# A change to a kernel

A Trainium2 kernel in raw Bass. Each change is traced through the code before it is run; then its result is given, and at the end why.

## The inputs

From the reference program:

~~~python
kernel_name = 'mk_adaln_ffn_d1_seqx_r8_6b32dc'
~~~

The reference program's inputs, by name, type and shape:

~~~text
x: float32 [4, 256, 256]
itok_B_0_15: int32 [4]
L0_cond_W: float32 [16, 256, 256]
L0_cond_b: float32 [16, 256]
L0_ffn_gate_w: float32 [256, 8]
L0_ffn_sw1: float32 [256, 352]
L0_ffn_sw2: float32 [352, 256]
L0_ffn_sw3: float32 [256, 352]
L0_ffn_rw1: float32 [8, 256, 176]
L0_ffn_rw2: float32 [8, 176, 256]
L0_ffn_rw3: float32 [8, 256, 176]
~~~

## The kernel

This version passes the check below. Parts that the changes do not touch are left out, as marked.

~~~python
from contextlib import ExitStack
import concourse.bass as bass
from concourse import mybir
F32 = mybir.dt.float32
F32R = mybir.dt.float32r
BF16 = mybir.dt.bfloat16
I32 = mybir.dt.int32
U32 = mybir.dt.uint32
FP16 = mybir.dt.float16
ALU = mybir.AluOpType
ACT = mybir.ActivationFunctionType
AX = mybir.AxisListType
P = 128
WARM_BEFORE_X = 13
WARM_BEFORE_CONDITION = 3
WARM_BEFORE_ROWS = 6
def adaln_moe_ffn(nc, x, ids, cond_w, cond_b, gate_w, sw1, sw2, sw3, rw1, rw2, rw3, out):
    B, S, D = x.shape
    E, _, F = rw1.shape
    FS = sw1.shape[1]
    KD = D // P
    TOK = B * S
    JS = S // P
    NT = TOK // P
    TOPK = 2
    HALVES = 2
    HT = TOK // HALVES
    BH = B // HALVES
    M0 = FS % P
    NSH = -(-FS // P)
    FH = F // 2
    F2 = 2 * F
    NE = cond_b.shape[0]
    NTILE = (TOPK * TOK + E * (P - 1)) // P
    PAD = TOPK * TOK
    FIRST_SPLIT = 5
    FIRST_DOWN = 11
    HI13, LO13, ROW = 0, KD * F2, 2 * KD * F2
    ROOM = TOK + P
    PER_WORD = 8
    NWORD = -(-NTILE // PER_WORD)
    assert KD == 2 and JS == 2 and HT == 512 and BH == 2 and NSH == 3 and E == 8 and NT == 8 and FH <= P
    NBH = 8
    NBY = 4
    GW = P + 2 * E
    rows_dram = nc.dram_tensor("rows_by_expert", [E * ROOM, D], F32, kind="Internal").ap()
    y_dram = nc.dram_tensor("expert_out_by_choice_and_token", [TOPK * TOK, D], F32, kind="Internal").ap()
    with ExitStack() as ctx:
        def sb(name, shape, dt=F32):
            return ctx.enter_context(nc.sbuf_tensor(name, shape, dt))
        def sem(name):
            return ctx.enter_context(nc.semaphore(name))
# ... lines 53 to 69 left out
        hT_area = sb("hT_area", [P, 2 * KD * TOK], F32R)
        hT_hi = hT_area[:, 0:KD * TOK].rearrange("p (k t) -> p k t", k=KD)
        hT_lo = hT_area[:, KD * TOK:2 * KD * TOK].rearrange("p (k t) -> p k t", k=KD)
        w2_hi = hT_area[0:FH, 0:E * 2 * D].rearrange("p (e c) -> p e c", e=E)
        h_area = sb("h_area", [P, NT * D])
# ... lines 75 to 79 left out
        w_all = sb("w_all", [P, E, ROW], F32R)
        sh2_raw = sb("sh2_raw", [P, NSH, D])
        raw2 = sb("raw2", [FH, E, 2, D])
        gT_hi = [sb(f"gT_hi{i}", [FH, 2 * P], F32R) for i in range(2)]
        gT_lo = [sb(f"gT_lo{i}", [FH, 2 * P], F32R) for i in range(2)]
        raw2_rows = raw2[:, :, :, :].rearrange("p e c d -> p e (c d)")
        gT_f32 = [sb(f"gT_f32_{i}", [FH, 2 * P]) for i in range(2)]
        sh_raw = sb("sh_raw", [P, 2 * KD, FS])
        sh_area = sb("sh_area", [P, E * 2 * D], F32R)
        sh_hi, sh_lo = [sh_area[:, n * 2 * KD * FS:(n + 1) * 2 * KD * FS].rearrange("p (k f) -> p k f", k=2 * KD)
                        for n in range(2)]
        w2_lo = sh_area[0:FH, :].rearrange("p (e c) -> p e c", e=E)
        gate_raw = sb("gate_raw", [P, KD, E])
        turn_and_gate = sb("turn_and_gate", [P, P + 2 * GW], F32R)
        ids_bc = sb("ids_bc", [NE, B], ids.dtype)
        expert_no = sb("expert_no", [NE, 1], I32)
        one_hot = sb("one_hot", [NE, B])
        biasT = sb("biasT", [P, KD, B])
        ident = sb("ident", [P, P])
        before = sb("before", [P, P], BF16)
        tile_no = sb("tile_no", [P, NWORD * PER_WORD], I32)
        choice_and_token = sb("choice_and_token", [P, TOPK * NT], I32)
        row_no = sb("row_no", [P, P], FP16)
        room_start = sb("room_start", [P, E], I32)
        base_int = sb("base_int", [1, 2 * JS * E], I32)
        base_row = sb("base_row", [1, 2 * JS * E], BF16)
        place_of = sb("place_of", [1, NWORD, PER_WORD])
        zeros = sb("zeros", [P, E + 1])
        logit = sb("logit", [P, NT, E])
        top8 = sb("top8", [P, NT, E])
        index8 = sb("index8", [P, NT, E], U32)
        chosen = sb("chosen", [P, TOPK, NT, E], BF16)
        both = sb("both", [P, NT + 1, E], BF16)
# ... lines 113 to 127 left out
        word_parts = sb("word_parts", [1, NWORD, PER_WORD])
        expert_words = sb("expert_words", [1, NWORD], I32)
        starts = sb("starts", [1, NWORD * PER_WORD], I32)
        expd = sb("expd", [P, NT, E + TOPK])
        exp_sum = sb("exp_sum", [P, NT])
        exp_inv = sb("exp_inv", [P, NT])
        weight = sb("weight", [P, NT, TOPK])
        bank = [ctx.enter_context(nc.psum_tensor(f"bank{i}", [P, 512], F32)) for i in range(8)]
        xT_ps = [bank[4], bank[5], bank[6], bank[7]]
        h_ps = [[bank[KD * b + m][:, 0:S] for m in range(KD)] for b in range(B)]
        bias_ps = bank[7]
        htok_ps = bank
        rank_ps = bank[0][:, 0:72].rearrange("p (t e) -> p t e", e=E)
        table_ps = bank[0][:, 72:72 + NTILE]
        scratch = bank[1]
        expert_ps = scratch[:, 0:E]
        tiles_ps = scratch[:, 16:16 + E + 1].bitcast(I32)
        tiles_to = scratch[:, 32:32 + E + 1]
        shift_step = scratch[0:1, 48:48 + E - 1]
        experts_past = scratch[0:1, 64:64 + NWORD * PER_WORD]
        start_sum = scratch[0:1, 96:96 + NWORD * PER_WORD]
        start_row = scratch[0:1, 128:128 + NWORD * PER_WORD]
        hsT_ps = [bank[4][:, 0:256], bank[5][:, 0:256]]
        gT_ps = [bank[0][0:FH, 0:256], bank[2][0:FH, 0:256]]
        up_ps = [bank[6][:, 0:F2], bank[7][:, 0:F2]]
        y_ps = [bank[1][:, 0:D], bank[3][:, 0:D]]
        sh_a = [bank[2], bank[4], bank[6]]
        sh_b = [bank[3], bank[5], bank[7]]
        y_acc = [[bank[1][:, 0:D], bank[5][:, D:2 * D]], [bank[4][:, 0:D], bank[4][:, D:2 * D]],
                 [bank[0][:, 0:D], bank[2][:, 0:D]], [bank[1][:, 0:D], bank[3][:, 0:D]]]
        x_in = [sem(f"x_in{b}") for b in range(B)]
        cw_in = [sem(f"cw_in{b}") for b in range(B)]
# ... lines 160 to 169 left out
        y_in = [sem(f"y_in{b}") for b in range(B)]
        out_stored = sem("out_stored")
        ident_ready = sem("ident_ready")
        consts_ready = sem("consts_ready")
        expert_no_ready = sem("expert_no_ready")
        dve_consts_ready = sem("dve_consts_ready")
        one_hot_ready = sem("one_hot_ready")
        xT_ready = sem("xT_ready")
        xT_f32_ready = [sem(f"xT_f32_ready{b}") for b in range(B)]
        bias_ps_ready = sem("bias_ps_ready")
        biasT_ready = sem("biasT_ready")
        h_ready = sem("h_ready")
        hT_hi_ready = sem("hT_hi_ready")
        hT_lo_ready = sem("hT_lo_ready")
        gate_hi_ready = sem("gate_hi_ready")
        gate_lo_ready = sem("gate_lo_ready")
        sh_hi_ready = sem("sh_hi_ready")
        sh_lo_pool = sem("sh_lo_pool")
        sh_lo_dve = sem("sh_lo_dve")
        htok_ready = sem("htok_ready")
        h_sb_ready = sem("h_sb_ready")
        logit_ready = sem("logit_ready")
        routing = sem("routing")
        both_ready = sem("both_ready")
        rank_ps_ready = sem("rank_ps_ready")
# ... lines 195 to 235 left out
        def condition_in(queue, engine, b):
            expert = engine.value_load(ids[0:1, b:b + 1], min_val=0, max_val=NE - 1)
            queue.dma_start(cw_raw[:, b].unsqueeze(1),
                            cond_w_tiled[bass.ds(expert, 1)].rearrange("e p k o -> p e k o")).then_inc(cw_in[b], 16)
        def shared_rows(c):
            return M0 if c == 0 else P
        def shared_cols(c):
            return slice(FS - M0, FS) if c == 0 else slice((c - 1) * P, c * P)
        groups = [(c, h) for c in range(NSH) for h in range(HALVES)]
        y_by_choice = y_dram.rearrange("(i b p j) d -> i b p (j d)", i=TOPK, b=B, j=JS)
        def read_rows(queue, i):
            for b in range(B):
                queue.dma_start(y_tok[:, b, i, :], y_by_choice[i, b]).then_inc(y_in[b], 16)
# ... lines 249 to 275 left out
            def load_tile(j, start):
                sp.dma_start(hs[j % NBH], rows_dram[bass.ds(start, P), :]).then_inc(rows_in[j % NBH], 16)
# ... lines 278 to 296 left out
        def _(pool):
            nc.gpsimd.memset(ident[:, :], 0.0).then_inc(ident_ready, 1)
            pool.dma_start(ids_bc[:, :], ids.to_broadcast([NE, B])).then_inc(ids_in, 16)
            nc.gpsimd.iota(expert_no[:, :], pattern=[[0, 1]], base=0, channel_multiplier=1).then_inc(expert_no_ready, 1)
            pool.wait_ge(ident_ready, 1)
            nc.gpsimd.affine_select(out=ident[:, :], in_=ident[:, :], compare_op=ALU.not_equal, fill=1.0,
                                    base=0, pattern=[[-1, P]], channel_multiplier=1).then_inc(ident_ready, 1)
            condition_in(pool, nc.gpsimd, 2)
            pool.wait_ge(ident_ready, 2)
            nc.gpsimd.tensor_copy(turn_and_gate[:, 0:P], ident[:, :])
            nc.gpsimd.tensor_copy(turn_and_gate[:, P + GW + 2 * E:], ident[:, :])
            nc.gpsimd.memset(turn_and_gate[:, GW:GW + P].bitcast(F32), 0.0).then_inc(ident_ready, 1)
            nc.gpsimd.memset(before[:, :], 1.0).then_inc(consts_ready, 1)
            nc.gpsimd.iota(row_int, pattern=[[1, P]], base=0, channel_multiplier=0).then_inc(consts_ready, 1)
# ... lines 311 to 321 left out
            def dispatch(b):
                pool.wait_ge(h_sb_ready, JS * (b + 1))
                pool.wait_ge(slot_ready, min(b, BH) + 1)
                for t in range(JS * b, JS * b + JS):
                    for i in range(TOPK):
                        nc.gpsimd.indirect_dma_start(
                            out=rows_dram, out_offset=bass.IndirectOffsetOnAxis(ap=slot[:, i, t:t + 1], axis=0),
                            in_=h_sb[:, t, :], in_offset=None).then_inc(dispatched, 16)
            dispatch(0)
            pool.wait_ge(sh_hi_ready, 1)
# ... lines 332 to 335 left out
            def scatter(j):
                if j < FIRST_DOWN:
                    pool.wait_ge(y_sb_ready, j + 1)
                else:
                    pool.wait_ge(late_y_ready, j - FIRST_DOWN + 1)
                nc.gpsimd.indirect_dma_start(
                    out=y_dram, out_offset=bass.IndirectOffsetOnAxis(ap=dest[:, j:j + 1], axis=0),
                    in_=y_sb[j % NBY], in_offset=None, bounds_check=PAD - 1, oob_is_err=False) \
                    .then_inc(scattered[j % NBY], 16)
            pool.wait_ge(dest_ready, 1)
# ... lines 346 to 348 left out
        def _(act):
            nc.scalar.preload_act_table(ACT.Exp)
            act.dma_start(x_sb[:, 0], x_tiled[0]).then_inc(x_in[0], 16)
            act.dma_start(x_sb[:, 1], x_tiled[1]).then_inc(x_in[1], 16)
            act.dma_start(gate_raw[:, :, :], gate_w.rearrange("(k p) e -> p k e", p=P)).then_inc(gate_in, 16)
            act.dma_start(bias_rows, cond_b).then_inc(bias_in, 16)
            condition_in(act, nc.scalar, 1)
            def xT_of(b):
                act.wait_ge(xT_ready, b + 1)
                nc.scalar.copy(xT_f32[b], xT_ps[b][:, :]).then_inc(xT_f32_ready[b], 1)
            def hT_hi_of(b, m):
                act.wait_ge(h_ready, KD * b + m + 1)
                if b == 0 and m == 0:
                    act.wait_ge(biasT_ready, 1)
                nc.scalar.activation(hT_hi[:, m, b * S:(b + 1) * S], h_ps[b][m], ACT.Identity,
                                     bias=biasT[:, m, b:b + 1]).then_inc(hT_hi_ready, 1)
            def sh_hi_of(c):
                cols = shared_cols(c)
                if c == 0:
                    act.wait_ge(sh_in, 16 * 2)
                nc.scalar.copy(sh_hi[:, :, cols], sh_raw[:, :, cols]).then_inc(sh_hi_ready, 1)
            def h_out_of(t):
                act.wait_ge(logit_ready, t + 1)
                nc.scalar.copy(h_sb[:, t, :].rearrange("p (k d) -> p k d", k=KD),
                               htok_ps[t][:, 0:KD * GW].rearrange("p (k d) -> p k d", k=KD)[:, :, 0:P]) \
                    .then_inc(h_sb_ready, 1)
            def shared_silu(g):
                c, h = groups[g]
                n = shared_rows(c)
                act.wait_ge(a_ready, g + 1)
                nc.scalar.activation(sil[0:n, c, h * HT:(h + 1) * HT], sh_a[g % 3][0:n, :], ACT.Silu) \
                    .then_inc(silu_ready, 1)
            xT_of(1)
            act.wait_ge(gate_in, 16)
            nc.scalar.copy(turn_and_gate[:, P:P + 2 * GW].rearrange("p (k c) -> p k c", k=KD)[:, :, 0:E],
                           gate_raw[:, :, :]).then_inc(gate_hi_ready, 1)
            hT_hi_of(0, 0)
            hT_hi_of(0, 1)
            xT_of(2)
            h_out_of(0)
            h_out_of(1)
            hT_hi_of(1, 0)
            hT_hi_of(1, 1)
            xT_of(3)
            hT_hi_of(2, 0)
            sh_hi_of(0)
            h_out_of(2)
            h_out_of(3)
            hT_hi_of(2, 1)
            hT_hi_of(3, 0)
            sh_hi_of(1)
            hT_hi_of(3, 1)
            sh_hi_of(2)
            for t in range(NT // 2, NT):
                h_out_of(t)
            act.wait_ge(shifted_ready, 1)
            nc.scalar.activation(expd[:, :, :], expd[:, :, :], ACT.Exp).then_inc(expd_ready, 1)
            nc.scalar.preload_act_table(ACT.Silu)
            def w13_hi_of(e):
                if e == 0:
                    act.wait_ge(raw13_in, 16 * 2 * KD * (E // 2))
                nc.scalar.copy(w_all[:, e, HI13:LO13], raw13_rows[:, e, :]).then_inc(w13_hi_ready, 1)
            for g in range(len(groups)):
                shared_silu(g)
# ... lines 413 to 418 left out
            def hsT_of(j):
                act.wait_ge(hsT_ps_ready, j + 1)
                nc.scalar.copy((hsT if j < FIRST_SPLIT else hsT_hi)[j % 2][:, :], hsT_ps[j % 2]).then_inc(hsT_ready, 1)
            def sil_of(j):
                act.wait_ge(up_ready, j + 1)
                nc.scalar.activation(gt[j % 2], up_ps[j % 2][:, 0:F], ACT.Silu).then_inc(sil_ready, 1)
            def gT_of(j):
                act.wait_ge(gT_ps_ready, j + 1)
                nc.scalar.copy((gT_f32 if j < FIRST_DOWN else gT_hi)[j % 2][:, :], gT_ps[j % 2]).then_inc(gT_ready, 1)
            def w2_hi_of(e):
                if e == 0:
                    act.wait_ge(raw2_in, 16 * 2)
                nc.scalar.copy(w2_hi[:, e, :], raw2_rows[:, e, :]).then_inc(w2_hi_ready, 1)
            def late_y_of(j):
                act.wait_ge(y_ps_ready, j + 1)
                act.wait_ge(scattered[j % NBY], 16 * (j // NBY))
                nc.scalar.copy(y_sb[j % NBY], y_ps[j % 2]).then_inc(late_y_ready, 1)
            hsT_of(0)
            for s in range(NTILE + 2):
# ... lines 438 to 447 left out
            for i in range(NBY):
                act.wait_ge(scattered[i], 16 * len(range(i, NTILE, NBY)))
            read_rows(act, 1)
        @block.vector
        def _(dve):
            for j in range(PER_WORD):
                nc.vector.memset(place_of[:, :, j:j + 1], float(E ** j))
            nc.vector.memset(both[:, NT, :], 0.0)
            nc.vector.memset(zeros[:, :], 0.0).then_inc(dve_consts_ready, 1)
            def lo_part(out_lo, value, hi):
                return nc.vector.tensor_tensor(out_lo, value, hi.bitcast(F32), ALU.subtract)
            def hT_lo_of(b, m):
                dve.wait_ge(hT_hi_ready, KD * b + m + 1)
                cols = slice(b * S, (b + 1) * S)
                nc.vector.scalar_tensor_tensor(
                    out=hT_lo[:, m, cols], in0=h_ps[b][m], scalar=biasT[:, m, b:b + 1],
                    in1=hT_hi[:, m, cols].bitcast(F32), op0=ALU.add, op1=ALU.subtract).then_inc(hT_lo_ready, 1)
            def shared_gate(g):
                c, h = groups[g]
                n = shared_rows(c)
                dve.wait_ge(silu_ready, g + 1)
                dve.wait_ge(b_ready, g + 1)
                toks = slice(h * HT, (h + 1) * HT)
                nc.vector.tensor_tensor(gated[0:n, c, toks], sil[0:n, c, toks], sh_b[g % 3][0:n, :],
                                        ALU.mult).then_inc(gated_ready, 1)
            steps = {}
            def step(name, instruction):
                steps[name] = len(steps) + 1
                instruction.then_inc(routing, 1)
            def after(*names):
                dve.wait_ge(routing, max(steps[name] for name in names))
            def two_highest_of(b):
                these = range(JS * b, JS * b + JS)
                for t in these:
                    dve.wait_ge(htok_ready, t + 1)
                    nc.vector.tensor_reduce(logit[:, t, :],
                                            htok_ps[t][:, P:P + 2 * E].rearrange("p (w e) -> p e w", w=2),
                                            AX.X, ALU.add).then_inc(logit_ready, 1)
                for t in these:
                    dve.wait_ge(logit_ready, t + 1)
                    step(f"highest {t}", nc.vector.max(top8[:, t, :], logit[:, t, :]))
                for t in these:
                    after(f"highest {t}")
                    step(f"index {t}", nc.vector.max_index(index8[:, t, :], top8[:, t, :], logit[:, t, :]))
            dve.wait_ge(ids_in, 16)
            dve.wait_ge(expert_no_ready, 1)
            nc.vector.tensor_scalar(one_hot[:, :], ids_bc[:, :], expert_no[:, 0:1], None, ALU.is_equal) \
                .then_inc(one_hot_ready, 1)
            dve.wait_ge(xT_ready, 1)
            nc.vector.tensor_copy(xT_f32[0], xT_ps[0][:, :]).then_inc(xT_f32_ready[0], 1)
            dve.wait_ge(bias_ps_ready, 1)
            nc.vector.tensor_copy(biasT[:, :, :], bias_ps[:, 0:KD * B].rearrange("p (m b) -> p m b", b=B)) \
                .then_inc(biasT_ready, 1)
            dve.wait_ge(gate_hi_ready, 1)
            gates = turn_and_gate[:, P:P + 2 * GW].rearrange("p (k c) -> p k c", k=KD)
            lo_part(gates[:, :, E:2 * E], gate_raw[:, :, :], gates[:, :, 0:E]).then_inc(gate_lo_ready, 1)
            parts = (slice(0, JS), slice(JS, 2 * JS), slice(2 * JS, NT))
            def choose(part):
                ts = parts[part]
                each = [TOPK, ts.stop - ts.start, E]
                after(f"index {ts.stop - 1}")
                if part == 0:
                    after("expert numbers")
                step(f"chosen {part}", nc.vector.tensor_tensor(
                    chosen[:, :, ts, :], expert_ps.unsqueeze(1).unsqueeze(1).to_broadcast([P] + each),
                    index8[:, ts, 0:TOPK].rearrange("p t i -> p i t").unsqueeze(3).to_broadcast([P] + each),
                    ALU.is_equal))
                after(f"chosen {part}")
                with nc.allow_low_precision(reason="zeros and ones"):
                    nc.vector.tensor_reduce(both[:, ts, :], chosen[:, :, ts, :].rearrange("p i t e -> p t e i"), AX.X,
                                            ALU.add).then_inc(both_ready, 1)
            def slots_of(part):
                ts = parts[part]
                dve.wait_ge(rank_ps_ready, part + 1)
                nc.vector.tensor_tensor(
                    picked[:, :, ts, :], chosen[:, :, ts, :],
                    rank_ps[:, ts, :].unsqueeze(1).to_broadcast([P, TOPK, ts.stop - ts.start, E]), ALU.mult) \
                    .then_inc(rank_read, 1)
                dve.wait_ge(rank_read, part + 1)
                with nc.allow_low_precision(reason="whole numbers below 2^24"):
                    nc.vector.tensor_reduce(slot[:, :, ts], picked[:, :, ts, :], AX.X, ALU.add).then_inc(slot_ready, 1)
            def sh_lo_of(c):
                cols = shared_cols(c)
                dve.wait_ge(sh_hi_ready, c + 1)
                lo_part(sh_lo[:, :, cols], sh_raw[:, :, cols], sh_hi[:, :, cols]).then_inc(sh_lo_dve, 1)
            def at_row_of(first, last):
                for n in range(first, last):
                    ready = nc.vector.tensor_scalar(at_row[:, n, :], row_no[:, :], slot_row[:, n // NT, n % NT:n % NT + 1],
                                                    choice_and_token[:, n:n + 1], ALU.is_equal, ALU.mult)
                ready.then_inc(at_row_ready, 1)
            def w13_lo_of(e):
                dve.wait_ge(w13_hi_ready, e + 1)
                lo_part(w_all[:, e, LO13:ROW], raw13_rows[:, e, :], w_all[:, e, HI13:LO13]).then_inc(w13_lo_ready, 1)
            def base_of(b, j, ready):
                dve.wait_ge(acc_ready, ready)
                nc.vector.tensor_tensor(x_sb[:, b, j, :], y_acc[b][j], x_sb[:, b, j, :], ALU.add).then_inc(base_ready, 1)
            hT_lo_of(0, 0)
            hT_lo_of(0, 1)
            two_highest_of(0)
            dve.wait_ge(h_sb_ready, 2)
            dve.wait_ge(consts_ready, 4)
            dve.wait_ge(dve_consts_ready, 1)
            step("expert numbers", nc.vector.tensor_scalar(expert_ps, tile_no[:, 0:E], -1.0, None, ALU.add))
            step("no tile below the first expert", nc.vector.memset(tiles_ps[:, 0:1], 0))
            choose(0)
            hT_lo_of(1, 0)
            slots_of(0)
            hT_lo_of(1, 1)
            hT_lo_of(2, 0)
            two_highest_of(1)
            choose(1)
            hT_lo_of(2, 1)
            hT_lo_of(3, 0)
            slots_of(1)
            hT_lo_of(3, 1)
            two_highest_of(2)
            two_highest_of(3)
            choose(2)
            nc.vector.tensor_tensor(expd[:, :, 0:E], logit[:, :, :], top8[:, :, 0:1].to_broadcast([P, NT, E]), ALU.subtract)
            nc.vector.tensor_tensor(expd[:, :, E:], top8[:, :, 0:TOPK], top8[:, :, 0:1].to_broadcast([P, NT, TOPK]),
                                    ALU.subtract).then_inc(shifted_ready, 1)
            slots_of(2)
            step("rows rounded up", nc.vector.tensor_scalar(rounded_up[:, :], rank_ps[:, NT, :], float(P - 1), None,
                                                            ALU.add))
            step("last start", nc.vector.tensor_tensor(last_start[:, :], rank_ps[:, NT, :], room_start[:, :], ALU.add))
            after("rows rounded up")
            step("tiles", nc.vector.tensor_scalar(tiles_ps[:, 1:E + 1], rounded_up[:, :], 7, None,
                                                  ALU.logical_shift_right))
            after("tiles", "no tile below the first expert")
            step("tiles below", nc.vector.tensor_tensor_scan(tiles_to, tiles_ps, zeros[:, 0:E + 1], 0.0, ALU.add, ALU.add))
            after("tiles below", "last start")
            step("shift", nc.vector.scalar_tensor_tensor(
                out=shift[:, :], in0=tiles_to[:, 1:E + 1], scalar=float(P), in1=last_start[:, :],
# ... lines 581 to 599 left out
            with nc.allow_low_precision(reason="whole numbers below 2^24"):
                nc.vector.tensor_reduce(expert_words[:, :], word_parts[:, :, :], AX.X, ALU.add).then_inc(words_ready, 1)
            after("row of a tile")
            nc.vector.tensor_scalar(starts[:, :], start_row, shift[0:1, 0:1], last_start[0:1, E - 1:E],
# ... lines 604 to 615 left out
            dve.wait_ge(expd_ready, 1)
            nc.vector.tensor_reduce(exp_sum[:, :], expd[:, :, 0:E], AX.X, ALU.add).then_inc(weighing, 1)
            after("slot by tiles")
            step("row", nc.vector.tensor_scalar(slot_row[:, :, :], slot_tiled[:, :, :], P - 1, None, ALU.bitwise_and))
# ... lines 620 to 644 left out
            dve.wait_ge(table_ready, 1)
            nc.vector.tensor_scalar(dest[:, :], table_ps, float(PAD), None, ALU.add).then_inc(dest_ready, 1)
            dve.wait_ge(filled, 16 * E)
            base_of(0, 0, 1)
            dve.wait_ge(weighing, 3)
            def gt_of(j):
                dve.wait_ge(sil_ready, j + 1)
                nc.vector.tensor_tensor(gt[j % 2], gt[j % 2], up_ps[j % 2][:, F:F2], ALU.mult).then_inc(gt_ready, 1)
            def y_out_of(j):
                dve.wait_ge(y_ps_ready, j + 1)
                if j >= NBY:
                    dve.wait_ge(scattered[j % NBY], 16 * (j // NBY))
                nc.vector.tensor_copy(y_sb[j % NBY], y_ps[j % 2]).then_inc(y_sb_ready, 1)
            def hsT_lo_of(j):
                dve.wait_ge(hsT_ready, j + 1)
                lo_part(hsT_lo[j % 2][:, :], hsT_ps[j % 2], hsT_hi[j % 2][:, :]).then_inc(hsT_lo_ready, 1)
            def gT_lo_of(j):
                dve.wait_ge(gT_ready, j + 1)
                lo_part(gT_lo[j % 2][:, :], gT_ps[j % 2], gT_hi[j % 2][:, :]).then_inc(gT_lo_ready, 1)
            def w2_lo_of(e):
                dve.wait_ge(w2_hi_ready, e + 1)
                lo_part(w2_lo[:, e, :], raw2_rows[:, e, :], w2_hi[:, e, :]).then_inc(w2_lo_ready, 1)
            def diagonals_of(t):
                for i in range(TOPK):
                    nc.vector.tensor_scalar(diagonal[t // JS - BH][i][:, :], ident[:, :], weight[:, t, i:i + 1],
                                            None, ALU.mult).then_inc(diagonal_ready, 1)
            for s in range(NTILE + 2):
                if FIRST_SPLIT <= s + 1 < NTILE:
# ... lines 673 to 687 left out
            x_row = x_sb[:, 1].rearrange("p j d -> p (j d)")
            nc.vector.tensor_tensor(x_row, bank[4][:, :], x_row, ALU.add).then_inc(base_ready, 1)
            def weigh(b, i, j):
                t = JS * b + j
                if i == 1:
                    dve.wait_ge(combining, min(t, JS * BH) + b // (B - 1) + 1)
                nc.vector.scalar_tensor_tensor(
                    out=x_sb[:, b, j, :], in0=y_tok[:, b, i, j * D:(j + 1) * D],
                    scalar=weight[:, t, i:i + 1], in1=x_sb[:, b, j, :],
                    op0=ALU.mult, op1=ALU.add).then_inc(combining if i == 0 else out_ready, 1)
            for b in range(BH):
                dve.wait_ge(y_in[b], 16 * TOPK)
# ... lines 700 to 705 left out
            for b in range(BH, B):
# ... lines 707 to 710 left out
                dve.wait_ge(weighed_ready, b - BH + 1)
                nc.vector.tensor_tensor(x_sb[:, b, 1, :], y_acc[b][1], x_sb[:, b, 1, :], ALU.add).then_inc(out_ready, 1)
        @block.tensor
        def _(pe):
            def keep_warm(times, unused=2):
                for _ in range(times):
                    nc.tensor.matmul(bank[unused][:, 0:2 * P], nc.const_aps.tensor(1.0, [P, P], BF16),
                                     nc.const_aps.tensor(1.0, [P, 2 * P], BF16), start=True, stop=True)
            def turn_x(b):
                pe.wait_ge(x_in[b], 16)
                for k in range(KD):
                    for j in range(JS):
                        last = nc.tensor.transpose(xT_ps[b][:, k * S + j * P:k * S + (j + 1) * P],
                                                   x_sb[:, b, j, k * P:(k + 1) * P], ident[:, :])
                last.then_inc(xT_ready, 1)
            def add_products(dst, operands, start, stop):
                for n, (w, v) in enumerate(operands):
                    last = nc.tensor.matmul(dst, w, v, start=start and n == 0, stop=stop and n == len(operands) - 1)
                return last
            def three_passes(dst, quads, start, stop):
                return add_products(dst, [(w, v) for w_hi, w_lo, v_hi, v_lo in quads
                                          for w, v in ((w_hi, v_hi), (w_lo, v_hi), (w_hi, v_lo))], start, stop)
            def condition(b, m):
                if m == 0:
                    pe.wait_ge(xT_f32_ready[b], 1)
                    pe.wait_ge(cw_in[b], 16)
                for k in range(KD):
                    last = nc.tensor.matmul(h_ps[b][m], cw_raw[:, b, k, m * P:(m + 1) * P],
                                            xT_f32[b][:, k * S:(k + 1) * S], start=(k == 0), stop=(k == KD - 1))
                last.then_inc(h_ready, 1)
            def h_by_token(b):
                pe.wait_ge(hT_hi_ready, KD * (b + 1))
                pe.wait_ge(hT_lo_ready, KD * (b + 1))
                if b == 0:
                    pe.wait_ge(ident_ready, 3)
                    pe.wait_ge(gate_lo_ready, 1)
                for t in range(JS * b, JS * b + JS):
                    cols = slice(t * P, (t + 1) * P)
                    both_halves = htok_ps[t][:, 0:GW + P]
                    second = htok_ps[t][:, P:GW + P]
                    nc.tensor.matmul(both_halves, hT_hi[:, 0, cols], turn_and_gate[:, 0:GW + P], start=True, stop=False)
                    nc.tensor.matmul(second, hT_hi[:, 1, cols], turn_and_gate[:, GW + P:], start=False, stop=False)
                    nc.tensor.matmul(second, hT_lo[:, 1, cols], turn_and_gate[:, GW + P:], start=False, stop=False)
                    nc.tensor.matmul(both_halves, hT_lo[:, 0, cols], turn_and_gate[:, 0:GW + P], start=False, stop=True) \
                        .then_inc(htok_ready, 1)
            def shared_up(g, w):
                c, h = groups[g]
                n = shared_rows(c)
                if w == 0:
                    if c == 0:
                        pe.wait_ge(sh_lo_pool, 1)
                    else:
                        pe.wait_ge(sh_lo_dve, c)
                if g < 3:
                    pe.wait_ge(h_sb_ready, 2 * g + 3 + w)
                elif w == 0:
                    pe.wait_ge(gated_ready, g - 2)
                toks = slice(h * HT, (h + 1) * HT)
                cols = shared_cols(c)
                three_passes((sh_a, sh_b)[w][g % 3][0:n, :],
                             [(sh_hi[:, KD * w + k, cols], sh_lo[:, KD * w + k, cols], hT_hi[:, k, toks], hT_lo[:, k, toks])
                              for k in range(KD)], True, True).then_inc((a_ready, b_ready)[w], 1)
            def shared_down(b, j):
                if b == 0 and j == 0:
                    pe.wait_ge(gated_ready, len(groups) - 1)
                    pe.wait_ge(sh2_in, 32)
                    pe.wait_ge(starts_ready, 1)
                toks = slice(b * S + j * P, b * S + (j + 1) * P)
                add_products(y_acc[b][j], [(gated[0:shared_rows(c), c, toks], sh2_raw[0:shared_rows(c), c, :])
                                           for c in range(NSH)], True, b < BH or j == 0).then_inc(acc_ready, 1)
            def ranks(part):
                ones = nc.const_aps.tensor(1.0, [P, P], BF16)
                first, last_tile = ((0, JS), (JS, 2 * JS), (2 * JS, NT))[part]
                end = last_tile if part < 2 else NT + 1
                pe.wait_ge(both_ready, part + 1)
                if part == 0:
                    pe.wait_ge(h_sb_ready, 1)
                else:
                    pe.wait_ge(rank_read, part)
                nc.tensor.matmul(rank_ps[:, first:end, :], before[:, :], both[:, first:end, :], start=True, stop=False)
                for t in range(end - 1):
                    to = max(first, t + 1)
                    nc.tensor.matmul(rank_ps[:, to:end, :], ones, both[:, t:t + 1, :].to_broadcast([P, end - to, E]),
                                     start=False, stop=False)
                nc.tensor.matmul(rank_ps[:, first:last_tile, :], ones[0:1, :],
                                 base_row[:, 0:(last_tile - first) * E].rearrange("p (t e) -> p t e", e=E),
                                 start=False, stop=True).then_inc(rank_ps_ready, 1)
            def table():
                pe.wait_ge(at_tile_ready, 1)
                pe.wait_ge(at_row_ready, 4)
                for n in range(TOPK * NT):
                    last = nc.tensor.matmul(table_ps, at_row[:, n, :], at_tile[:, n, :], start=(n == 0),
                                            stop=(n == TOPK * NT - 1))
                last.then_inc(table_ready, 1)
            keep_warm(WARM_BEFORE_X)
            pe.wait_ge(ident_ready, 2)
            turn_x(0)
            keep_warm(WARM_BEFORE_CONDITION)
            turn_x(1)
            pe.wait_ge(one_hot_ready, 1)
            pe.wait_ge(bias_in, 16)
            for m in range(KD):
                last = nc.tensor.matmul(bias_ps[:, m * B:(m + 1) * B], bias_rows[:, m * P:(m + 1) * P], one_hot[:, :],
                                        start=True, stop=True)
            last.then_inc(bias_ps_ready, 1)
            condition(0, 0)
            condition(0, 1)
            turn_x(2)
            h_by_token(0)
            condition(1, 0)
            condition(1, 1)
            ranks(0)
            pe.wait_ge(biasT_ready, 1)
            turn_x(3)
            condition(2, 0)
            h_by_token(1)
            condition(2, 1)
            condition(3, 0)
            ranks(1)
            condition(3, 1)
            h_by_token(2)
            h_by_token(3)
            shared_up(0, 0)
            ranks(2)
            shared_up(0, 1)
            for g in range(1, len(groups)):
# ... lines 837 to 841 left out
            def turn_rows(j):
                pe.wait_ge(rows_in[j % NBH], 16 * (j // NBH + 1))
                if j == 0:
                    pe.wait_ge(gated_ready, len(groups) - 1)
                for k in range(KD):
                    last = nc.tensor.transpose(hsT_ps[j % 2][:, k * P:(k + 1) * P], hs[j % NBH][:, k * P:(k + 1) * P],
                                               ident[:, :])
                last.then_inc(hsT_ps_ready, 1)
            def expert_of(j):
                return (words[j // PER_WORD] >> (3 * (j % PER_WORD))) & (E - 1)
            def up(j):
                e = expert_of(j)
                if j >= FIRST_SPLIT:
# ... lines 855 to 858 left out
                    for k in range(KD):
# ... lines 860 to 862 left out
                        products += [(hsT_hi[j % 2][:, rows], hi), (hsT_lo[j % 2][:, rows], hi),
                                     (hsT_hi[j % 2][:, rows], lo)]
                    add_products(up_ps[j % 2], products, True, True).then_inc(up_ready, 1)
                    return
                pe.wait_ge(hsT_ready, j + 1)
# ... lines 868 to 870 left out
                products = [(hsT[j % 2][:, k * P:(k + 1) * P],
                             raw13[:, bass.ds(e, 1), k, :, :].rearrange("p e w f -> p (e w f)")) for k in range(KD)]
                add_products(up_ps[j % 2], products, True, True).then_inc(up_ready, 1)
            def turn_gated(j):
                pe.wait_ge(gt_ready, j + 1)
                if j == 0:
                    pe.wait_ge(dest_ready, 1)
                for c in range(2):
                    last = nc.tensor.transpose(gT_ps[j % 2][:, c * P:(c + 1) * P], gt[j % 2][:, c * FH:(c + 1) * FH],
                                               ident[:, :])
                last.then_inc(gT_ps_ready, 1)
            def down(j):
                e = expert_of(j)
# ... lines 884 to 887 left out
                if j >= FIRST_DOWN:
# ... lines 889 to 892 left out
                    for c in range(2):
# ... lines 894 to 896 left out
                        products += [(gT_hi[j % 2][:, rows], hi), (gT_lo[j % 2][:, rows], hi),
                                     (gT_hi[j % 2][:, rows], lo)]
                    add_products(y_ps[j % 2], products, True, True).then_inc(y_ps_ready, 1)
                    return
                pe.wait_ge(gT_ready, j + 1)
# ... lines 902 to 904 left out
                products = [(gT_f32[j % 2][:, c * P:(c + 1) * P],
                             raw2[:, bass.ds(e, 1), c, :].rearrange("p e d -> p (e d)")) for c in range(2)]
                add_products(y_ps[j % 2], products, True, True).then_inc(y_ps_ready, 1)
            shared_down(0, 0)
            turn_rows(0)
# ... lines 910 to 930 left out
            for b in range(BH, B):
                pe.wait_ge(y_in[b], 16 * TOPK)
                add_products(y_acc[b][1], [(diagonal[b - BH][i][:, :], y_tok[:, b, i, D:2 * D]) for i in range(TOPK)],
                             False, True).then_inc(weighed_ready, 1)
_INS = ['x', 'itok_B_0_15', 'L0_cond_W', 'L0_cond_b', 'L0_ffn_gate_w', 'L0_ffn_sw1', 'L0_ffn_sw2', 'L0_ffn_sw3',
        'L0_ffn_rw1', 'L0_ffn_rw2', 'L0_ffn_rw3']
def kernel(**inputs):
# ... lines 938 to 943 left out
    for name in _INS:
# ... lines 945 to 948 left out
        args.append(nc.dram_tensor(f"in_{name}_dram", a.shape, _mybir.dt.from_np(a.dtype), kind="ExternalInput").ap())
    x = arrays["in_x_dram"]
    out = nc.dram_tensor("out_dram", x.shape, _mybir.dt.from_np(x.dtype), kind="ExternalOutput").ap()
# ... lines 952 to 955 left out
~~~

## The check

Each version is built for the chip and then run in the instruction-level simulator with its race detector on. The run must end, and the outputs must be finite and agree with the reference within bounds. A version can fail by a data race, a semaphore race, a deadlock, NaN or inf, wrong values, a read of memory that it has not written, or a refusal by the build. The simulator fills memory that was never written with NaN and refuses most reads of bytes that still belong to an earlier tile. The race detector takes semaphore waits and drains, with what follows from them, as order. Queue order serves between TensorE's matmuls and transposes, except in the row-tile case below; on another engine it does not order a compute instruction's write after an earlier compute instruction's read, whatever the distance. It also counts as data races, when nothing orders them, two engines on one PSUM bank and 32-partition quadrant, reads included; two matmuls from different row tiles of one tiling mode into one bank and quadrant; and two Pool instructions in which different Q7 cores both read or both write the same 16 partitions, the cores being counted from each operand's start partition. A wait on an engine's compute instruction covers its earlier compute instructions. Most reads of SBUF or PSUM bytes last written under another tensor's name are refused, padding included.

## Change 1, to the kernel above

~~~diff
--- before.py
+++ after.py
@@ -89,6 +89,7 @@
         sh_hi, sh_lo = [sh_area[:, n * 2 * KD * FS:(n + 1) * 2 * KD * FS].rearrange("p (k f) -> p k f", k=2 * KD)
                         for n in range(2)]
         w2_lo = sh_area[0:FH, :].rearrange("p (e c) -> p e c", e=E)
+        first_h = sb("first_h", [P, KD, S])
         gate_raw = sb("gate_raw", [P, KD, E])
         turn_and_gate = sb("turn_and_gate", [P, P + 2 * GW], F32R)
         ids_bc = sb("ids_bc", [NE, B], ids.dtype)
@@ -137,6 +138,7 @@
         h_ps = [[bank[KD * b + m][:, 0:S] for m in range(KD)] for b in range(B)]
         bias_ps = bank[7]
         htok_ps = bank
+        first_gate_ps = bank[4]
         rank_ps = bank[0][:, 0:72].rearrange("p (t e) -> p t e", e=E)
         table_ps = bank[0][:, 72:72 + NTILE]
         scratch = bank[1]
@@ -179,6 +181,11 @@
         bias_ps_ready = sem("bias_ps_ready")
         biasT_ready = sem("biasT_ready")
         h_ready = sem("h_ready")
+        first_h_act = sem("first_h_act")
+        first_h_dve = sem("first_h_dve")
+        first_gate_ready = sem("first_gate_ready")
+        first_hi_ready = sem("first_hi_ready")
+        first_lo_ready = sem("first_lo_ready")
         hT_hi_ready = sem("hT_hi_ready")
         hT_lo_ready = sem("hT_lo_ready")
         gate_hi_ready = sem("gate_hi_ready")
@@ -358,8 +365,6 @@
                 nc.scalar.copy(xT_f32[b], xT_ps[b][:, :]).then_inc(xT_f32_ready[b], 1)
             def hT_hi_of(b, m):
                 act.wait_ge(h_ready, KD * b + m + 1)
-                if b == 0 and m == 0:
-                    act.wait_ge(biasT_ready, 1)
                 nc.scalar.activation(hT_hi[:, m, b * S:(b + 1) * S], h_ps[b][m], ACT.Identity,
                                      bias=biasT[:, m, b:b + 1]).then_inc(hT_hi_ready, 1)
             def sh_hi_of(c):
@@ -368,7 +373,10 @@
                     act.wait_ge(sh_in, 16 * 2)
                 nc.scalar.copy(sh_hi[:, :, cols], sh_raw[:, :, cols]).then_inc(sh_hi_ready, 1)
             def h_out_of(t):
-                act.wait_ge(logit_ready, t + 1)
+                if t < JS:
+                    act.wait_ge(htok_ready, t + 1)
+                else:
+                    act.wait_ge(logit_ready, t + 1)
                 nc.scalar.copy(h_sb[:, t, :].rearrange("p (k d) -> p k d", k=KD),
                                htok_ps[t][:, 0:KD * GW].rearrange("p (k d) -> p k d", k=KD)[:, :, 0:P]) \
                     .then_inc(h_sb_ready, 1)
@@ -382,8 +390,10 @@
             act.wait_ge(gate_in, 16)
             nc.scalar.copy(turn_and_gate[:, P:P + 2 * GW].rearrange("p (k c) -> p k c", k=KD)[:, :, 0:E],
                            gate_raw[:, :, :]).then_inc(gate_hi_ready, 1)
-            hT_hi_of(0, 0)
-            hT_hi_of(0, 1)
+            act.wait_ge(h_ready, 1)
+            act.wait_ge(biasT_ready, 1)
+            nc.scalar.activation(first_h[:, 0, :], h_ps[0][0], ACT.Identity, bias=biasT[:, 0, 0:1]) \
+                .then_inc(first_h_act, 1)
             xT_of(2)
             h_out_of(0)
             h_out_of(1)
@@ -395,6 +405,8 @@
             h_out_of(2)
             h_out_of(3)
             hT_hi_of(2, 1)
+            act.wait_ge(first_h_dve, 1)
+            nc.scalar.copy(hT_hi[:, :, 0:S], first_h[:, :, :]).then_inc(first_hi_ready, 1)
             hT_hi_of(3, 0)
             sh_hi_of(1)
             hT_hi_of(3, 1)
@@ -457,7 +469,7 @@
             def lo_part(out_lo, value, hi):
                 return nc.vector.tensor_tensor(out_lo, value, hi.bitcast(F32), ALU.subtract)
             def hT_lo_of(b, m):
-                dve.wait_ge(hT_hi_ready, KD * b + m + 1)
+                dve.wait_ge(hT_hi_ready, KD * (b - 1) + m + 1)
                 cols = slice(b * S, (b + 1) * S)
                 nc.vector.scalar_tensor_tensor(
                     out=hT_lo[:, m, cols], in0=h_ps[b][m], scalar=biasT[:, m, b:b + 1],
@@ -478,11 +490,17 @@
                 dve.wait_ge(routing, max(steps[name] for name in names))
             def two_highest_of(b):
                 these = range(JS * b, JS * b + JS)
-                for t in these:
-                    dve.wait_ge(htok_ready, t + 1)
-                    nc.vector.tensor_reduce(logit[:, t, :],
-                                            htok_ps[t][:, P:P + 2 * E].rearrange("p (w e) -> p e w", w=2),
-                                            AX.X, ALU.add).then_inc(logit_ready, 1)
+                if b == 0:
+                    dve.wait_ge(first_gate_ready, 1)
+                    nc.vector.tensor_reduce(logit[:, 0:JS, :],
+                                            first_gate_ps[:, 0:JS * 2 * E].rearrange("p (t w e) -> p t e w", t=JS, w=2),
+                                            AX.X, ALU.add).then_inc(logit_ready, JS)
+                else:
+                    for t in these:
+                        dve.wait_ge(htok_ready, t + 1)
+                        nc.vector.tensor_reduce(logit[:, t, :],
+                                                htok_ps[t][:, P:P + 2 * E].rearrange("p (w e) -> p e w", w=2),
+                                                AX.X, ALU.add).then_inc(logit_ready, 1)
                 for t in these:
                     dve.wait_ge(logit_ready, t + 1)
                     step(f"highest {t}", nc.vector.max(top8[:, t, :], logit[:, t, :]))
@@ -541,8 +559,9 @@
             def base_of(b, j, ready):
                 dve.wait_ge(acc_ready, ready)
                 nc.vector.tensor_tensor(x_sb[:, b, j, :], y_acc[b][j], x_sb[:, b, j, :], ALU.add).then_inc(base_ready, 1)
-            hT_lo_of(0, 0)
-            hT_lo_of(0, 1)
+            dve.wait_ge(h_ready, 2)
+            dve.wait_ge(biasT_ready, 1)
+            nc.vector.tensor_scalar(first_h[:, 1, :], h_ps[0][1], biasT[:, 1, 0:1], None, ALU.add).then_inc(first_h_dve, 1)
             two_highest_of(0)
             dve.wait_ge(h_sb_ready, 2)
             dve.wait_ge(consts_ready, 4)
@@ -557,6 +576,8 @@
             two_highest_of(1)
             choose(1)
             hT_lo_of(2, 1)
+            dve.wait_ge(first_hi_ready, 1)
+            lo_part(hT_lo[:, :, 0:S], first_h[:, :, :], hT_hi[:, :, 0:S]).then_inc(first_lo_ready, 1)
             hT_lo_of(3, 0)
             slots_of(1)
             hT_lo_of(3, 1)
@@ -739,11 +760,8 @@
                                             xT_f32[b][:, k * S:(k + 1) * S], start=(k == 0), stop=(k == KD - 1))
                 last.then_inc(h_ready, 1)
             def h_by_token(b):
-                pe.wait_ge(hT_hi_ready, KD * (b + 1))
-                pe.wait_ge(hT_lo_ready, KD * (b + 1))
-                if b == 0:
-                    pe.wait_ge(ident_ready, 3)
-                    pe.wait_ge(gate_lo_ready, 1)
+                pe.wait_ge(hT_hi_ready, KD * b)
+                pe.wait_ge(hT_lo_ready, KD * b)
                 for t in range(JS * b, JS * b + JS):
                     cols = slice(t * P, (t + 1) * P)
                     both_halves = htok_ps[t][:, 0:GW + P]
@@ -753,6 +771,22 @@
                     nc.tensor.matmul(second, hT_lo[:, 1, cols], turn_and_gate[:, GW + P:], start=False, stop=False)
                     nc.tensor.matmul(both_halves, hT_lo[:, 0, cols], turn_and_gate[:, 0:GW + P], start=False, stop=True) \
                         .then_inc(htok_ready, 1)
+            def first_h_by_token():
+                pe.wait_ge(first_h_act, 1)
+                pe.wait_ge(first_h_dve, 1)
+                pe.wait_ge(ident_ready, 3)
+                pe.wait_ge(gate_lo_ready, 1)
+                for t in range(JS):
+                    last = add_products(first_gate_ps[:, 2 * E * t:2 * E * t + 2 * E],
+                                        [(first_h[:, k, t * P:(t + 1) * P],
+                                          turn_and_gate[:, P + k * GW:P + k * GW + 2 * E].bitcast(F32)) for k in range(KD)],
+                                        True, True)
+                last.then_inc(first_gate_ready, 1)
+                for t in range(JS):
+                    for k in range(KD):
+                        last = nc.tensor.transpose(htok_ps[t][:, k * GW:k * GW + P], first_h[:, k, t * P:(t + 1) * P],
+                                                   ident[:, :])
+                    last.then_inc(htok_ready, 1)
             def shared_up(g, w):
                 c, h = groups[g]
                 n = shared_rows(c)
@@ -765,6 +799,8 @@
                     pe.wait_ge(h_sb_ready, 2 * g + 3 + w)
                 elif w == 0:
                     pe.wait_ge(gated_ready, g - 2)
+                if g == 0 and w == 0:
+                    pe.wait_ge(first_lo_ready, 1)
                 toks = slice(h * HT, (h + 1) * HT)
                 cols = shared_cols(c)
                 three_passes((sh_a, sh_b)[w][g % 3][0:n, :],
@@ -816,10 +852,10 @@
             condition(0, 0)
             condition(0, 1)
             turn_x(2)
-            h_by_token(0)
+            first_h_by_token()
             condition(1, 0)
+            ranks(0)
             condition(1, 1)
-            ranks(0)
             pe.wait_ge(biasT_ready, 1)
             turn_x(3)
             condition(2, 0)
~~~

### Trace

1. The hunks, in order.
- New SBUF tensor `first_h` [128, 2, 256] F32, 2,048 bytes per partition.
- `first_gate_ps = bank[4]`, and five new semaphores.
- ACT: the `biasT_ready` wait leaves `hT_hi_of`; `h_out_of(t)` for t < 2 waits on `htok_ready`; `hT_hi_of(0, *)` becomes an activation into `first_h[:, 0]`; a late copy writes `hT_hi[:, :, 0:S]`.
- DVE: `hT_lo_of` counts shift by 2; `two_highest_of(0)` reads bank 4 and increments `logit_ready` by 2; `first_h[:, 1]` is written; a late `lo_part` writes batch 0 of `hT_lo`.
- PE: `h_by_token` waits shift, `first_h_by_token` is new, `shared_up` waits on `first_lo_ready`, and `ranks(0)` moves ahead of `condition(1, 1)`.

2. Space. The growth is 2 KiB per partition and the sizes in lines 53 to 69 are not printed, so no total can be formed. The PSUM alias adds nothing.

3. Who else uses bank 4? `xT_ps[0]` is bank 4, read by DVE's copy that increments `xT_f32_ready[0]`. `condition(0, 0)` waits on that before PE reaches `first_h_by_token`. The next writer is `condition(2, 0)` through `h_ps[2][0]`. DVE's read of bank 4 must precede it. PE runs `ranks(0)` first, with `pe.wait_ge(both_ready, 1)`; DVE issues that increment in `choose(0)`, after the logit reduce, and `after("index 1")` depends on it. The order stands.

4. Banks 0 and 1. `h_ps[0][0]` is bank 0, read by ACT into `first_h`; `h_ps[0][1]` is bank 1, read by DVE. `pe.wait_ge(first_h_act, 1)` and `pe.wait_ge(first_h_dve, 1)` precede the transposes into those banks. During those reads PE may write bank 1 (`condition(0, 1)`) beside ACT's bank 0 read, or bank 6 (`turn_x(2)`); DVE waits for `h_ready` 2 before bank 1. No bank meets two engines.

5. ACT now reads `htok_ps[0]` without waiting for DVE. Could DVE be in the same bank? DVE's reduce is in bank 4. Its next bank 1 accesses, `expert_ps` and `tiles_ps`, follow `dve.wait_ge(h_sb_ready, 2)`, so both ACT copies are over. `ranks(0)` writes bank 0 after `h_sb_ready` 1. For t = 2 the old `logit_ready` wait of 3 remains, which keeps ACT behind DVE in bank 2.

6. Columns. GW = 128 + 16 = 144. Transposes write columns 0:128 and 144:272 of each bank; `h_out_of` reads exactly these, from `0:288` in rows of 144 cut to 128. Nothing unwritten is read. The gate operand for k = 0 is 128:144 and for k = 1 is 272:288. `gates`, starting at 128 with pitch 144, puts hi and lo precisely there. ACT's hi part and DVE's lo part are covered by `gate_lo_ready`, since DVE waited for `gate_hi_ready`.

7. Accumulation in bank 4: t = 0 writes columns 0:16 with start at k = 0 and adds at k = 1; t = 1 starts again at 16:32. The second start clears the bank's bits, but group 0 is finished and a start clears bits and not data, as the Trainium skill's PSUM page states. Both operands are fp32 after the bitcast. Logits are h times (hi + lo), reduced over w in `p t e w`; output [128, 2, 8] matches. Transposes pass fp32 values through the F32 `ident`. The values agree with the former path's meaning.

8. `logit_ready` counts. DVE makes it 2 with one instruction; waits for 1 and 2 are met, and t = 2 and t = 3 bring 3 and 4, up to 8. Is a compute increment of 2 legal? The Trainium skill's overview says "compute semaphores by 1", while the printed code uses only 1 on compute instructions. No printed builder check refuses 2, and nothing in the code shows one accepting it. It remains a residual risk of a build refusal.

9. `hT_hi_ready` and `hT_lo_ready` now end at 6. ACT issues (1,0), (1,1), (2,0), (2,1), (3,0), (3,1). `hT_lo_of(1, 0)` waits for 1, `hT_lo_of(2, 1)` for 4, `hT_lo_of(3, 1)` for 6. `h_by_token(1)` waits for 2 and 2, `h_by_token(3)` for 6 and 6. These match. Lines left out might wait on the same semaphores with old counts; no printed line does.

10. The removed waits. `biasT_ready` on ACT is taken before the `first_h` activation, ahead of every `hT_hi_of`. `ident_ready` 3 and `gate_lo_ready` now sit in `first_h_by_token`, before any `h_by_token`.

11. ACT's copy reads `first_h[:, 0]`, which ACT itself wrote, and waits only on `first_h_dve`. Is that same-engine read ordered? `h_out_of(0)` came earlier and waited on `htok_ready` 1, which PE gave after waiting on `first_h_act`. That chain covers ACT's own write; DVE's half has its direct wait.

12. DVE's late `lo_part` reads `first_h` and `hT_hi[:, :, 0:S]` after `first_hi_ready`; ACT had by then waited on `first_h_dve`, so DVE's own write returns through a semaphore as well. All three operands are [128, 2, 256] in SBUF from partition 0. On PE only `shared_up` reads batch 0 of `hT_hi` and `hT_lo` now, and PE waits on `first_lo_ready` in its first call, which includes ACT's copy.

13. Deadlock with `ranks(0)` earlier. PE stops there until `both_ready` 1. DVE needs `first_gate_ready`, `h_sb_ready` 2 and constants; ACT needs `xT_ready` 3 from `turn_x(2)` and `htok_ready` 2, all issued before. `choose(0)` needs no `hT_hi`. PE then gives `h_ready` 4, ACT passes `hT_hi_of(1, 1)`, DVE passes `slots_of(0)` and `hT_lo_of(1, 1)`.

14. Further on: DVE at `first_hi_ready` has passed `hT_lo_of(2, 1)`; ACT's copy follows `hT_hi_of(2, 1)` directly and needs only `first_h_dve`. PE at that time may be at `ranks(1)`, whose `both_ready` 2 came before from `choose(1)`. `slots_of(1)` then finds `rank_ps_ready` 2. There is no cycle.

15. Later overwrites: `w2_hi` reuses `hT_area`. DVE's late read comes before all of its `gated_ready` increments, and PE's shared reads precede `turn_rows(0)`, whose product ACT awaits in `hsT_of(0)`. Part of this region is left out; what is printed gives no hole.

16. Weighing. The riskiest new access is the gate product in bank 4, closed by `both_ready` in `ranks(0)` before `condition(2, 0)`; next is ACT's own-write read, closed through `htok_ready`. The increment of 2 and unseen counts are the remaining doubts. A pass is expected.

Verdict before the run: it passes the check (chance of passing: 82 in 100).

### Result

The version passed the check. It also gave the right result on a Trainium2 chip.

## Why change 1 passed

A near version failed with a data race:

~~~text
PsumBankConflict: PSUM bank conflict (core 0): DVE READ(bank4) and the earlier PE WRITE(bank4) both use PSUM bank 4, partitions 0-31, and nothing orders them: the earlier instruction is PE instruction #38 and engine DVE is only synchronized with PE instructions through #36.
Prior Instruction I-1419 :  PE Matmult out=[dt.float32@bank4_set+16:[[512, 128], [1, 16]]] in=[dt.float32@turn_and_gate_set+272:[[416, 128], [1, 16]], dt.float32@first_h_set+384:[[512, 128], [1, 128]]] start_tensor_calc=False stop_tensor_calc=True tile_size=(128, 128) tile_position=(0, 0)  update:S[first_gate_ready]++1
[cut]
~~~

From that version to this one:

~~~diff
--- before.py
+++ after.py
@@ -491,13 +491,15 @@
             def two_highest_of(b):
                 these = range(JS * b, JS * b + JS)
-                for t in these:
-                    if b == 0:
-                        dve.wait_ge(first_gate_ready, t + 1)
-                        both_parts = first_gate_ps[:, 2 * E * t:2 * E * t + 2 * E]
-                    else:
+                if b == 0:
+                    dve.wait_ge(first_gate_ready, 1)
+                    nc.vector.tensor_reduce(logit[:, 0:JS, :],
+                                            first_gate_ps[:, 0:JS * 2 * E].rearrange("p (t w e) -> p t e w", t=JS, w=2),
+                                            AX.X, ALU.add).then_inc(logit_ready, JS)
+                else:
+                    for t in these:
                         dve.wait_ge(htok_ready, t + 1)
-                        both_parts = htok_ps[t][:, P:P + 2 * E]
-                    nc.vector.tensor_reduce(logit[:, t, :], both_parts.rearrange("p (w e) -> p e w", w=2),
-                                            AX.X, ALU.add).then_inc(logit_ready, 1)
+                        nc.vector.tensor_reduce(logit[:, t, :],
+                                                htok_ps[t][:, P:P + 2 * E].rearrange("p (w e) -> p e w", w=2),
+                                                AX.X, ALU.add).then_inc(logit_ready, 1)
                 for t in these:
                     dve.wait_ge(logit_ready, t + 1)
@@ -776,8 +778,9 @@
                 pe.wait_ge(gate_lo_ready, 1)
                 for t in range(JS):
-                    add_products(first_gate_ps[:, 2 * E * t:2 * E * t + 2 * E],
-                                 [(first_h[:, k, t * P:(t + 1) * P],
-                                   turn_and_gate[:, P + k * GW:P + k * GW + 2 * E].bitcast(F32)) for k in range(KD)],
-                                 True, True).then_inc(first_gate_ready, 1)
+                    last = add_products(first_gate_ps[:, 2 * E * t:2 * E * t + 2 * E],
+                                        [(first_h[:, k, t * P:(t + 1) * P],
+                                          turn_and_gate[:, P + k * GW:P + k * GW + 2 * E].bitcast(F32)) for k in range(KD)],
+                                        True, True)
+                last.then_inc(first_gate_ready, 1)
                 for t in range(JS):
                     for k in range(KD):
~~~

The place where this could most easily have broken is bank 4. PE writes both tiles' gate logits there, columns 0:16 and 16:32, and DVE reduces them. The rule, from the check and the PSUM skill page, goes by bank and quadrant, not by columns: PE writing 16:32 while DVE reads 0:16 is a conflict.

In the near version PE incremented `first_gate_ready` after each t, and DVE ran `dve.wait_ge(first_gate_ready, t + 1)` before each reduce. After t = 0 DVE was ordered only behind that tile's matmuls, while PE went on to t = 1 in the same bank. The message shows this: the PE write is at bank4+16, and DVE is synchronized through #36 against #38. #38 carries the second increment, so the DVE read is likely the reduce for t = 0.

The passing version hangs the increment on the last matmul only, `last.then_inc(first_gate_ready, 1)` after the loop, and reduces both tiles in one instruction after `dve.wait_ge(first_gate_ready, 1)`. PE's transposes that follow in `first_h_by_token` go to banks 0 and 1. Its next bank 4 write, `condition(2, 0)`, stands behind `pe.wait_ge(both_ready, 1)` in `ranks(0)`, which DVE reaches only after the reduce.

The trace in hindsight. The forecast was right. Step 3 decided the later side: `both_ready` puts the reduce before `condition(2, 0)`. The earlier side, that `first_gate_ready` comes once after both tiles' matmuls, was never tested; step 7 treats the two groups' bits and values only, and step 13 names the wait for progress. That is where the near version failed.

Step 4 is right to give "PE may write bank 1 (`condition(0, 1)`) beside ACT's bank 0 read, or bank 6 (`turn_x(2)`)" as a full list: `first_h_by_token` waits for `first_h_act` first, so those two are all that PE writes before it. 

The result settles step 8's doubt: `.then_inc(logit_ready, JS)`, an increment of 2, was accepted and ran on the chip. It also settles the unseen counts of step 9 and the left-out region of step 15.

To carry over, when one engine fills a PSUM bank in several groups and another reads it, and the writer does not wait for the read before its next group, check that the reader's wait covers the last write to that bank and quadrant, not only the columns it reads; a semaphore per group then leaves the next group's matmul racing the read.
